# A change to a kernel

A Trainium2 kernel in raw Bass. Each change is traced through the code before it is run; then its result is given, and at the end why.

## The inputs

From the reference program:

~~~python
kernel_name = 'mk_adj_resnorm_d2_adj_r2_546a28'
_drawn_inputs = setup_inputs
def setup_inputs(seed: int=0):
    np.random.seed(seed)
    _w = jnp.asarray
    def _rec_inputs():
        import jax
        import jax.numpy as jnp
        _gk = jax.random.key(seed)
        x = -0.0004776 + 1.001 * jax.random.normal(jax.random.fold_in(_gk, 1), (1354, 512), jnp.float32)
        _a = jax.random.bernoulli(jax.random.fold_in(_gk, 2), 0.00295421, (1354, 1354))
        _a = jnp.logical_or(_a, jnp.eye(1354, dtype=bool))
        _af = _a.astype(jnp.float32)
        adj = _af
        return (x, adj)
    x, adj = _rec_inputs()
    def _L0_gnn_setup():
        import jax, jax.numpy as jnp
        import numpy as np
        N, H, E, HEADS = (1500, 512, 10000, 8)
        DK = H // HEADS
        key = jax.random.key(seed)
        k1, k2, k3, k4 = jax.random.split(key, 4)
        inst_feature = jax.random.normal(k1, (N, H), dtype=jnp.float32)
        rel_pair_index = jax.random.randint(k2, (E, 2), 0, N, dtype=jnp.int64)
        agg = jnp.zeros((N, N), dtype=jnp.float32)
        agg = agg.at[rel_pair_index[:, 0], rel_pair_index[:, 1]].set(1.0)
        agg = agg.at[jnp.arange(N), jnp.arange(N)].set(1.0)
        std = float(np.sqrt(2.0 / (H + DK)))
        Wq = jax.random.normal(k3, (H, H), dtype=jnp.float32) * std
        Wk = jax.random.normal(k4, (H, H), dtype=jnp.float32) * std
        bq = jnp.zeros((H,), dtype=jnp.float32)
        bk = jnp.zeros((H,), dtype=jnp.float32)
        return {'inst_feature': inst_feature, 'aggregator_matrix': agg, 'rel_pair_index': rel_pair_index, 'Wq': Wq, 'bq': bq, 'Wk': Wk, 'bk': bk}
    _L0_gnn_all = _L0_gnn_setup()
    _L0_gnn_in = {k: v for k, v in _L0_gnn_all.items() if k in ('rel_pair_index', 'Wq', 'bq', 'Wk', 'bk')}
    del _L0_gnn_all
    def _L1_gnn_setup():
        import jax, jax.numpy as jnp
        import numpy as np
        N = 4096
        IN_FEATURES = 512
        OUT_FEATURES = 512
        key = jax.random.key(seed)
        k_x, k_adj, k_w, k_b = jax.random.split(key, 4)
        x = jax.random.normal(k_x, (N, IN_FEATURES), dtype=jnp.float32)
        adj = jax.random.uniform(k_adj, (N, N), dtype=jnp.float32)
        stdv = 1.0 / np.sqrt(OUT_FEATURES)
        weight = jax.random.uniform(k_w, (IN_FEATURES, OUT_FEATURES), dtype=jnp.float32, minval=-stdv, maxval=stdv)
        bias = jax.random.uniform(k_b, (OUT_FEATURES,), dtype=jnp.float32, minval=-stdv, maxval=stdv)
        return {'x': x, 'adj': adj, 'weight': weight, 'bias': bias}
    _L1_gnn_all = _L1_gnn_setup()
    _L1_gnn_in = {k: v for k, v in _L1_gnn_all.items() if k in ('weight', 'bias')}
    del _L1_gnn_all
    return {'x': x, 'adj': adj, 'L0_gnn_rel_pair_index': _L0_gnn_in['rel_pair_index'], 'L0_gnn_Wq': _L0_gnn_in['Wq'], 'L0_gnn_bq': _L0_gnn_in['bq'], 'L0_gnn_Wk': _L0_gnn_in['Wk'], 'L0_gnn_bk': _L0_gnn_in['bk'], 'L1_gnn_weight': _L1_gnn_in['weight'], 'L1_gnn_bias': _L1_gnn_in['bias']}
def setup_inputs(seed=0):
    import zlib
    import numpy as np
    out = dict(_drawn_inputs(seed))
    spreads = {'L0_gnn_bq': (0.0, 2.0), 'L0_gnn_bk': (0.0, 2.0)}
    factors = {'L0_gnn_Wq': 40.394, 'L0_gnn_Wk': 46.139, 'L1_gnn_bias': 3.95}
    for name, (base, spread) in spreads.items():
        noise = np.random.default_rng([zlib.crc32(name.encode()), seed]).standard_normal(out[name].shape)
        drawn = base * np.exp(spread * noise) if base else spread * noise
        out[name] = jnp.asarray(drawn.astype(out[name].dtype))
    for name, factor in factors.items():
        out[name] = (out[name] * factor).astype(out[name].dtype)
    return out
~~~

## The kernel

This version passes the check below. Parts that the changes do not touch are left out, as marked.

~~~python
import numpy as np
import concourse.bass as bass
from concourse import mybir
from contextlib import ExitStack
N = 1354
H = 512
E = 10000
HEADS = 8
DK = H // HEADS
P = 128
T = (N + P - 1) // P
LAST = N - (T - 1) * P
NP = T * P
KF = H // P
EP = P
EC = -(-E // EP)
SLOTS = 64
TOP = 8
LOOKED = 47
LEFT = EC - LOOKED
EB = 4
WP = P // 2
WORD_ONE = 2.0 ** -6
LOOKS = (LEFT + EB - 1) // EB
HOT_PARTS = 3
FIRST_PARTS = ((0, 3), (3, 6), (6, 9), (9, T))
WORDS_BEFORE = {2: (2,), 3: (3,), 4: (4,), 5: (5, 6), 6: (7, 8), 7: (9, 10)}
CASTS_AFTER = {0: (4,), 1: (5,), 2: (6,), 3: (7, 8), 4: (9,), 5: (10,)}
LOOKS_IN = {8: (0, 1, 2, 3), 9: (4, 5, 6, 7)}
LOOK_AT = (0, 3, 6, 9)
MIX_ORDER = [(u, k) for k in range(T - 1) for u in range(2)] + [(u, T - 1) for u in range(2)] + [(u, k) for u in range(2, 12) for k in range(T)]
OUT_ORDER = (*range(5), T - 1, *range(5, T - 1))
BIAS_ROW = SLOTS - 1
SPANS = [(0, 512), (512, 1024), (1024, N)]
UNITS = KF * len(SPANS)
HALF = H // 2
LAST_PARTS = ((0, 320), (320, H))
OUTS = 6
EARLY = 2
RING = 3
YS = 4
GW = H + 2
XS = 64.0
WS = 256.0
WQS = 16.0
VS = 2.0 ** 12
TINY = float(np.float32(1e-7))
A0 = float(np.float32(np.exp(-1e-7)))
EPS = 1e-5
FAR = 4096.0
GONE = -1e30
def resnorm_graph(nc, x, adj, pairs, pairs_left, b_qk, w1, b1, adj_t, adj_cols, wq_t, wk_t, adj_diag, out):
    f32, f16, bf16, i32 = mybir.dt.float32, mybir.dt.float16, mybir.dt.bfloat16, mybir.dt.int32
    i16, u8 = mybir.dt.int16, mybir.dt.uint8
    ALU, ACT, AX = mybir.AluOpType, mybir.ActivationFunctionType, mybir.AxisListType
    width = [P] * (T - 1) + [LAST]
    with ExitStack() as ctx:
        def sb(name, shape, dt=f32):
            return ctx.enter_context(nc.sbuf_tensor(name, shape, dt))
        def sem(name):
            return ctx.enter_context(nc.semaphore(name))
        row_dram = nc.dram_tensor("row_dram", [LEFT * EP], f16, kind="Internal").ap()
        col_dram = nc.dram_tensor("col_dram", [LEFT * EP], u8, kind="Internal").ap()
        sums_dram = nc.dram_tensor("sums_dram", [NP, GW], f32, kind="Internal").ap()
        live_map = nc.dram_tensor("live_map", [N, N], f32, kind="Internal").ap()
        live_flat = live_map.rearrange("i (j o) -> (i j) o", o=1)
        adj_flat = adj.rearrange("i (j o) -> (i j) o", o=1)
        x_sb = sb("x_sb", [P, T, H])
        xs = sb("xs", [P, 2, T, H], f16)
        x1s = sb("x1s", [P, 2, T, H], f16)
        adjT = sb("adjT", [P, T, NP], f16)
        stage = sb("stage", [P, RING, NP])
# ... lines 73 to 76 left out
        wraw = sb("wraw", [P, 3 * KF * H])
# ... lines 78 to 88 left out
        stackL = sb("stackL", [P, NP], f16)
        bit_eye = sb("bit_eye", [P, T, WP + 1], f16)
        fold_eye = sb("fold_eye", [P, WP], f16)
        folded = sb("folded", [P, WP], i32)
        fold_in = sb("fold_in", [P, 2, WP], i32)
        table = sb("table", [P, P], f16)
        stackR = sb("stackR", [P, 2, H], f16)
        ident = sb("ident", [P, P])
        ones = sb("ones", [P, P])
        ones16 = sb("ones16", [P, P], f16)
# ... lines 99 to 106 left out
        ed_i = sb("ed_i", [P, EC, 2], i32)
# ... lines 108 to 153 left out
        def take(n):
            nonlocal at
            at += n
            return raw[:, at - n:at]
        EXTRA = SLOTS + 3
# ... lines 159 to 184 left out
        tr = [ctx.enter_context(nc.psum_tensor(f"tr{i}", [P, 512], f32)) for i in range(3)]
        tr16 = [b[:, :].bitcast(f16) for b in tr]
        acc = [ctx.enter_context(nc.psum_tensor(f"acc{i}", [P, 512], f32)) for i in range(5)]
        WORD, PRE, TOT, CMP = 0, EC, EC + TOP, EC + 2 * TOP + 4
        edges_loaded, left_loaded, w1_loaded, wq_loaded, wk_loaded, bias_loaded = map(sem, ("edges_loaded", "left_loaded", "w1_loaded", "wq_loaded", "wk_loaded", "bias_loaded"))
        x_loaded = [sem(f"x_loaded{i}") for i in range(4)]
        adj_loaded = [sem(f"adj_loaded{i}") for i in range(RING)]
        diag_loaded, counts_stored, idx_ready, edges_looked_up = map(sem, ("diag_loaded", "counts_stored", "idx_ready", "edges_looked_up"))
        row_stored, col_stored, row_spread, col_spread = map(sem, ("row_stored", "col_stored", "row_spread", "col_spread"))
        y_stored = [sem(f"y_stored{i}") for i in range(YS)]
        pad_zeroed, consts, slot_consts, late_consts, bit_eye_ready = map(sem, ("pad_zeroed", "consts", "slot_consts", "late_consts", "bit_eye_ready"))
        dve_step, pool_step, edges_split = map(sem, ("dve_step", "pool_step", "edges_split"))
        x_hi, x_lo, w1_hi, w1_lo = map(sem, ("x_hi", "x_lo", "w1_hi", "w1_lo"))
        first_cast, adj_cast, words_done, words_folded, table_ready = map(sem, ("first_cast", "adj_cast", "words_done", "words_folded", "table_ready"))
        first_loaded = [sem(f"first_loaded{i}") for i in range(len(FIRST_PARTS))]
        hot_ready, looked, picked, selected = map(sem, ("hot_ready", "looked", "picked", "selected"))
        sums_done, coefs_ready = map(sem, ("sums_done", "coefs_ready"))
        y_ready, stats_ready, x1_ready, x1_hi, x1_lo = map(sem, ("y_ready", "stats_ready", "x1_ready", "x1_hi", "x1_lo"))
# ... lines 203 to 222 left out
        def rows(ap2d, t):
            return ap2d[t * P:t * P + width[t], :]
        KEYS = 1
        KEY_TURNS = 5
        ROWS = KEYS + T * KEY_TURNS
        HEAD_TURNS = 4
        TAIL = 5 + HEADS * HEAD_TURNS
        ROW_TURNS = TAIL + 9
        HALVES = ROWS + T * ROW_TURNS
        MIX = HALVES + 1
        MIX_TURNS = 2
        FINISHED = MIX + KF * MIX_TURNS
        ROW_STEPS = 8 + HEADS * 11 + 3 + 3
        def overflow(eng):
            eng.wait_ge(count_ready, 1)
            return eng.If(eng.value_load(count_i[0:1, 0:1], min_val=0, max_val=E) > SLOTS)
# ... lines 239 to 252 left out
        def general_pool(pool):
            pool.wait_ge(map_idx_ready, 1)
            pool.wait_ge(map_zeroed, 16 * T)
            for c in range(EC):
                nc.gpsimd.indirect_dma_start(
                    out=live_flat, out_offset=bass.IndirectOffsetOnAxis(ap=ed_idx[0:EP, c:c + 1], axis=0),
                    in_=ones[0:EP, 0:1], in_offset=None, bounds_check=N * N - 1, oob_is_err=False).then_inc(map_marked, 16)
                pool.wait_ge(map_marked, 16 * (c + 1))
            pool.wait_ge(turn, FINISHED)
# ... lines 262 to 312 left out
        def general_act(act):
            A = nc.scalar
# ... lines 315 to 344 left out
        def general_dve(dve):
            V = nc.vector
# ... lines 347 to 349 left out
            def step(ins):
                nonlocal k
                k += 1
                ins.then_inc(general_step, 1)
                dve.wait_ge(general_step, base + k)
# ... lines 355 to 442 left out
        def out_bank(t):
            return (acc[3], tr[1], acc[2], acc[4], acc[0], acc[1])[t % OUTS]
        def last_bank(half):
            return (out_bank(T - 1), tr[0])[half]
        def sum_bank(i):
            return (acc[0], acc[1], tr[2])[i % 3]
        def mix_bank(u):
            return acc[(2, 4, 0, 1)[u % 4]]
        def y4(t):
            return (y if t % 4 < 2 else xd)[:, t % 2, :]
        def edge_slice(n):
            return slice(n * EB * EP, min((n + 1) * EB, LEFT) * EP)
        @block.sync
        def _(sp):
            sp.dma_start(ed_i[:], pairs.rearrange("(p c) two -> p c two", p=EP)).then_inc(edges_loaded, 16)
            for g, (a, b) in enumerate(FIRST_PARTS):
                sp.dma_start(stage[:, 0:2, a * P:b * P],
                             adj_t[0:2].rearrange("t p c -> p t c")[:, :, a * P:b * P]).then_inc(first_loaded[g], 16)
                if g < 3:
                    sp.dma_start(x_sb[:, a:b, :], x[a * P:b * P, :].rearrange("(t p) h -> p t h", p=P)).then_inc(x_loaded[g], 16)
            sp.dma_start(x_sb[:, T - 2, :], rows(x, T - 2)).then_inc(x_loaded[3], 16)
            sp.dma_start(x_sb[0:64, T - 1, :], x[(T - 1) * P:(T - 1) * P + 64, :]).then_inc(x_loaded[3], 16)
            sp.wait_ge(pad_zeroed, 1)
            sp.dma_start(x_sb[64:LAST, T - 1, :], x[(T - 1) * P + 64:N, :]).then_inc(x_loaded[3], 16)
            def load_adj(t):
                if t >= RING + 2:
                    sp.wait_ge(adj_cast, t - RING - 1)
                elif t >= RING:
                    sp.wait_ge(first_cast, len(FIRST_PARTS))
                sp.dma_start(stage[:, t % RING, :], adj_t[t]).then_inc(adj_loaded[t % RING], 16)
            load_adj(2)
            sp.wait_ge(edges_split, 2)
            sp.dma_start(row_dram.rearrange("(c p) -> c p", c=LEFT), row16[:]).then_inc(row_stored, 16)
            sp.dma_start(col_dram.rearrange("(c p) -> c p", c=LEFT), col8[:]).then_inc(col_stored, 16)
            load_adj(3)
            load_adj(4)
            load_adj(5)
            load_adj(6)
            sp.wait_ge(row_stored, 16)
            sp.dma_start(hot[:, :], row_dram.partition_broadcast(P)).then_inc(row_spread, 16)
            load_adj(7)
            sp.wait_ge(col_stored, 16)
            sp.dma_start(cols[:, :], col_dram.partition_broadcast(P)).then_inc(col_spread, 16)
            for t in range(8, T):
                load_adj(t)
            sp.dma_start(bias_row[:, :], b1.rearrange("(o h) -> o h", o=1)).then_inc(bias_row_loaded, 16)
            sp.dma_start(bias_col[:, :, :], b_qk).then_inc(bias_loaded, 16)
            sp.wait_ge(adj_cast, T - 2)
            sp.dma_start(w1_raw, w1.rearrange("(k p) o -> p k o", p=P)).then_inc(w1_loaded, 16)
            sp.dma_start(wT[:, 0], wq_t.rearrange("(k p) o -> p k o", p=P)).then_inc(wq_loaded, 16)
            sp.dma_start(wT[:, 1], wk_t.rearrange("(k p) o -> p k o", p=P)).then_inc(wk_loaded, 16)
            sp.wait_ge(bias_split, 2)
            sp.dma_start(stackR[BIAS_ROW:BIAS_ROW + 1, :, :], bias_hl[:, :, :]).then_inc(biased, 16)
            with overflow(sp):
                general_sp(sp)
            for n, t in enumerate(OUT_ORDER[:-1]):
                sp.wait_ge(z_normed, n + 1)
                sp.dma_start(rows(out, t), y4(n)[0:width[t]]).then_inc(out_stored[n % 4], 16)
            sp.wait_ge(z_normed, T)
            sp.wait_ge(z_half_normed, 1)
            sp.dma_start(rows(out, OUT_ORDER[-1])[0:64, :], y4(T - 1)[0:64, :]).then_inc(last_stored[0], 16)
            for b in range(4):
                sp.wait_ge(out_stored[b], 16 * len(range(b, T - 1, 4)))
            for half in range(2):
                sp.wait_ge(last_stored[half], 16)
        @block.gpsimd
        def _(pool):
            nc.gpsimd.memset(x_sb[64:P, T - 1, :], 0.0).then_inc(pad_zeroed, 1)
            pool.wait_ge(pad_zeroed, 1)
            nc.gpsimd.memset(eps[:], EPS).then_inc(consts, 1)
            nc.gpsimd.memset(ones16[:], 1.0).then_inc(pool_step, 1)
            nc.gpsimd.memset(ones[:], 1.0).then_inc(pool_step, 1)
            nc.gpsimd.memset(ident[:], 0.0).then_inc(pool_step, 1)
            pool.wait_ge(pool_step, 3)
            nc.gpsimd.affine_select(out=fold_eye[:], in_=ones16[:, 0:WP], compare_op=ALU.is_equal, fill=0.0,
                                    base=0, pattern=[[-1, WP]], channel_multiplier=1).then_inc(pool_step, 1)
            pool.wait_ge(pool_step, 4)
            nc.gpsimd.affine_select(out=fold_eye[:], in_=fold_eye[:], compare_op=ALU.not_equal, fill=float(2 ** T),
                                    base=-WP, pattern=[[-1, WP]], channel_multiplier=1).then_inc(consts, 1)
            nc.gpsimd.memset(bit_eye[:, :, WP:WP + 1], 1.0).then_inc(consts, 1)
            nc.gpsimd.iota(row_no[:], pattern=[[P, T]], base=0, channel_multiplier=1,
                           allow_small_or_imprecise_dtypes=True).then_inc(consts, 1)
            nc.gpsimd.affine_select(out=ident[:], in_=ident[:], compare_op=ALU.not_equal, fill=1.0,
                                    base=0, pattern=[[-1, P]], channel_multiplier=1).then_inc(slot_consts, 1)
            nc.gpsimd.affine_select(out=below16[:], in_=ones16[:], compare_op=ALU.is_gt, fill=0.0,
                                    base=0, pattern=[[1, P]], channel_multiplier=-1).then_inc(slot_consts, 1)
            nc.gpsimd.iota(slot_of[:].rearrange("p (a b) -> p a b", a=2), pattern=[[0, 2], [1, SLOTS]], base=0, channel_multiplier=0,
                           allow_small_or_imprecise_dtypes=True).then_inc(slot_consts, 1)
            nc.gpsimd.memset(earlier[:], 1.0).then_inc(late_consts, 1)
            for half in range(2):
                pool.wait_ge(late_consts, 1 + half)
# ... lines 534 to 553 left out
            nc.gpsimd.indirect_dma_start(
                out=xsub, out_offset=None, in_=x,
                in_offset=bass.IndirectOffsetOnAxis(ap=slot_i[:, 0:1], axis=0)).then_inc(xsub_in, 16)
            pool.wait_ge(counts_stored, 16)
            for b in range(YS):
                pool.wait_ge(y_stored[b], 16 * len(range(b, T, YS)))
            nc.gpsimd.indirect_dma_start(
                out=gsub, out_offset=None, in_=sums_dram,
                in_offset=bass.IndirectOffsetOnAxis(ap=slot_i[:, 0:1], axis=0)).then_inc(gsub_in, 16)
            pool.wait_ge(adj_cast, T - 2)
            nc.gpsimd.indirect_dma_start(
                out=col_rows, out_offset=None, in_=adj_cols,
                in_offset=bass.IndirectOffsetOnAxis(ap=slot_i[0:BIAS_ROW, 0:1], axis=0)).then_inc(cols_in, 16)
            pool.wait_ge(ones_laid, 1)
            for rows_in in (cols_in, xsub_in, xobj_in, gsub_in):
                pool.wait_ge(rows_in, 16)
            nc.gpsimd.tensor_copy(stackL[0:BIAS_ROW, 0:N], col_rows).then_inc(cols_laid, 1)
            pool.wait_ge(cols_laid, 1)
            with overflow(pool):
                general_pool(pool)
        @block.scalar
        def _(act):
            def cast_adj(t):
                act.wait_ge(adj_loaded[t % RING], 16 * (t // RING + (t % RING == 2)))
                nc.scalar.copy(adjT[:, :, t * P:(t + 1) * P],
                               stage[:, t % RING, :].rearrange("p (k i) -> p k i", k=T)).then_inc(adj_cast, 1)
            def cast_first(g):
                a, b = FIRST_PARTS[g]
                act.wait_ge(first_loaded[g], 16)
                nc.scalar.copy(adjT[:, a:b, 0:2 * P].rearrange("p k (t i) -> p t k i", t=2),
                               stage[:, 0:2, a * P:b * P].rearrange("p t (k i) -> p t k i", i=P)).then_inc(first_cast, 1)
            def root(s, floor):
                return nc.scalar.activation(s[:, 10:11], s[:, 7:8], ACT.Sqrt, bias=floor)
            def high_x(g):
                act.wait_ge(x_loaded[g], 16 if g < 3 else 48)
                for t in range(*FIRST_PARTS[g]):
                    nc.scalar.mul(xs[:, 0, t, :], x_sb[:, t, :], XS).then_inc(x_hi, 1)
            act.dma_start(left_i, pairs_left).then_inc(left_loaded, 16)
            act.dma_start(aii_all, adj_diag).then_inc(diag_loaded, 16)
            act.wait_ge(consts, 1)
            nc.scalar.activation(table_loader[:, 0:1], eps[:], ACT.Sqrt)
            act.wait_ge(consts, 2)
            for k in range(T):
                nc.scalar.mul(bit_eye[:, k, 0:WP], fold_eye[:], WORD_ONE * 2 ** k).then_inc(bit_eye_ready, 1)
            for g in range(len(FIRST_PARTS)):
                cast_first(g)
                high_x(g)
            cast_adj(2)
            cast_adj(3)
            for i in range(T):
                act.wait_ge(moments_ready, i + 1)
# ... lines 605 to 620 left out
            def mix_high(u):
                i, j = SPANS[u // KF]
                act.wait_ge(mix_done, u + 1)
                nc.scalar.mul(mix[:, 0, u % KF, i:j], mix_bank(u)[:, 0:j - i], 1.0 / XS).then_inc(mix_hi, 1)
# ... lines 625 to 684 left out
        def _(dve):
            steps = 0
            def step(ins):
                nonlocal steps
                steps += 1
                ins.then_inc(dve_step, 1)
                dve.wait_ge(dve_step, steps)
            V = nc.vector
            dve.wait_ge(edges_loaded, 16)
            e_i, e, o2, eok = ed_i[0:EP], ed[0:EP], ok2[0:EP], ed_ok[0:EP]
            step(V.tensor_copy(e, e_i))
            step(V.tensor_scalar(o2, e, 0.0, float(N), ALU.is_lt, ALU.mult))
# ... lines 697 to 704 left out
            def edge_keys():
                step(V.tensor_tensor(eok, e[:, :, 0], e[:, :, 1], ALU.not_equal))
                step(V.tensor_tensor(eok, eok, ein, ALU.mult))
                step(V.scalar_tensor_tensor(ed_key[0:EP], e[:, :, 0], 2048.0, e[:, :, 1], ALU.mult, ALU.add))
                step(V.scalar_tensor_tensor(ed_key[0:EP], ed_key[0:EP], 1.0, eok, ALU.add, ALU.mult))
            def split_left():
                dve.wait_ge(left_loaded, 16)
                step(V.tensor_copy(left, left_i))
                step(V.tensor_scalar(left_n.bitcast(f32), left, 0.0, float(N), ALU.is_lt, ALU.mult))
                step(V.tensor_tensor(left, left, left_n.bitcast(f32), ALU.add))
                step(V.tensor_copy(left_n, left))
                step(V.tensor_scalar(left_n, left_n, P - 1, None, ALU.bitwise_and))
                V.tensor_copy(row16[:], left_n[:, :, 0]).then_inc(edges_split, 1)
                V.tensor_copy(col8[:], left_n[:, :, 1]).then_inc(edges_split, 1)
            def edge_bits():
                whole, block_no = ed_n[0:EP, LOOKED:EC], ed_block[0:EP, LOOKED:EC]
                step(V.tensor_copy(whole, e[:, LOOKED:EC, 1]))
                step(V.tensor_scalar(block_no, whole, 7, 15, ALU.logical_shift_right, ALU.bitwise_and))
                step(V.tensor_scalar(block_no, block_no, 127, 1 << 23, ALU.add, ALU.mult))
                step(V.tensor_copy(ed_bit[0:EP, LOOKED:EC], block_no.bitcast(f32)))
            def split_x(t):
                dve.wait_ge(x_hi, t + 1)
                V.scalar_tensor_tensor(xs[:, 1, t, :], x_sb[:, t, :], XS, xs[:, 0, t, :],
                                       ALU.mult, ALU.subtract).then_inc(x_lo, 1)
            def fold(i):
                bank, new = tr[i % 2], fold_in[:, i % 2, :]
                dve.wait_ge(words_done, i + 1)
                V.tensor_copy(counts[:, i, 0:1], bank[:, WP:WP + 1]).then_inc(dve_step, 1)
                V.tensor_scalar(folded[:] if i == 0 else new, bank[:, 0:WP], 1.0 / WORD_ONE, None, ALU.mult).then_inc(words_folded, 1)
                if i:
                    dve.wait_ge(words_folded, i + 1)
                    V.tensor_tensor(folded[:], folded[:], new, ALU.bitwise_or).then_inc(dve_step, 1)
                nonlocal steps
                steps += 2 if i else 1
            def coefs(ts):
                dve.wait_ge(dve_step, steps)
                col = slice(ts[0], ts[-1] + 1)
                step(V.scalar_tensor_tensor(gain[:, col], counts[:, col, 0], XS, two_c0[:, col], ALU.mult, ALU.add))
                step(V.reciprocal(gain[:, col], gain[:, col]))
                step(V.tensor_tensor(inv[:, col], gain[:, col], neg_c0[:, col], ALU.mult))
                step(V.tensor_scalar(inv[:, col], inv[:, col], 1.0, None, ALU.add))
                V.scalar_tensor_tensor(eps_row[:, col], inv[:, col], EPS, inv[:, col], ALU.mult, ALU.mult).then_inc(coefs_ready, len(ts))
            def moments(s, v):
                step(V.bn_stats(s[:, 0:6], v))
                return V.bn_aggr(s[:, 6:8], s[:, 0:6])
            def scale_shift(s):
                step(V.reciprocal(s[:, 8:9], s[:, 10:11]))
                return V.tensor_scalar(s[:, 9:10], s[:, 6:7], -1.0, s[:, 8:9], ALU.mult, ALU.mult)
            def hot_part(n):
                a, b = LEFT * EP * n // HOT_PARTS, LEFT * EP * (n + 1) // HOT_PARTS
                dve.wait_ge(row_spread, 16)
                V.tensor_scalar(hot[:, a:b], hot[:, a:b], row_no[:, 0:1], None, ALU.is_equal).then_inc(hot_ready, 1)
            def pick(n):
                dve.wait_ge(looked, n + 1)
                dve.wait_ge(col_spread, 16)
                part, bank = edge_slice(n), tr[n % 2]
                V.scalar_tensor_tensor(hot[:, part], cols[:, part], row_no[:, 0:1], bank[:, 0:part.stop - part.start],
                                       ALU.is_equal, ALU.mult).then_inc(picked, 1)
            def mix_low(u):
                i, j = SPANS[u // KF]
                dve.wait_ge(mix_hi, u + 1)
                V.scalar_tensor_tensor(mix[:, 1, u % KF, i:j], mix_bank(u)[:, 0:j - i], 1.0 / XS, mix[:, 0, u % KF, i:j],
                                       ALU.mult, ALU.subtract).then_inc(mix_lo, 1)
            fits = slot[:, 8:9]
            dve.wait_ge(consts, 4)
            dve.wait_ge(diag_loaded, 16)
            step(V.tensor_copy(counts[:, :, 1], aii_all))
            step(V.tensor_scalar(neg_c0, aii_all, XS, -XS / A0, ALU.mult, ALU.add))
            step(V.tensor_scalar(two_c0, neg_c0, -2.0, None, ALU.mult))
            split_left()
            for t in range(T):
                split_x(t)
            for t in range(2):
                fold(t)
            coefs((0, 1))
            edge_keys()
            edge_bits()
            def add_sums(i):
                dve.wait_ge(sums_done, i + 1)
                dve.wait_ge(coefs_ready, i + 1)
                if i >= YS:
                    dve.wait_ge(x1_ready, i - YS + 1)
                    dve.wait_ge(y_stored[i % YS], 16 * (i // YS))
                V.scalar_tensor_tensor(y4(i), sum_bank(i)[:, :], gain[:, i:i + 1], x_sb[:, i, :],
                                       ALU.mult, ALU.add).then_inc(y_ready, 1)
                dve.wait_ge(y_ready, i + 1)
                if i >= 2:
                    dve.wait_ge(x1_ready, i - 1)
                moments(st[:, i % 2], y4(i)).then_inc(moments_ready, 1)
            def scale_shift_of(i):
                dve.wait_ge(root_ready, i + 1)
                scale_shift(st[:, i % 2]).then_inc(stats_ready, 1)
            def low_x1(i):
                dve.wait_ge(x1_hi, i + 1)
                V.scalar_tensor_tensor(x1s[:, 1, i, :], x_sb[:, i, :], XS, x1s[:, 0, i, :],
                                       ALU.mult, ALU.subtract).then_inc(x1_lo, 1)
# ... lines 801 to 804 left out
            def left_candidates():
                dve.wait_ge(selected, 1)
                step(V.tensor_copy(word, acc[3][0:EP, WORD:WORD + LEFT]))
                step(V.tensor_tensor(word, word, bit, ALU.bitwise_and))
                step(V.scalar_tensor_tensor(left_cand, word, 0.0, ekey[:, LOOKED:EC], ALU.is_gt, ALU.mult))
                step(V.max(left_key, left_cand))
                step(V.tensor_copy(left_i8[:, 0], left_key))
                step(V.tensor_scalar(left_i8[:, 1], left_i8[:, 0], 11, None, ALU.logical_shift_right))
                step(V.tensor_scalar(left_i8[:, 2], left_i8[:, 0], 2047, None, ALU.bitwise_and))
                step(V.scalar_tensor_tensor(pos[0:EP, 0], left_i8[:, 1], float(N), left_i8[:, 2], ALU.mult, ALU.add))
                V.tensor_scalar(ti[:, 3], pos[0:EP, 0], -1.0, 0.0, ALU.add, ALU.max).then_inc(top_ready, 1)
            def left_over():
                step(V.scalar_tensor_tensor(ed_junk[0:EP, LOOKED:EC], left_cand, 0.0, ones[0:EP, 0:LEFT], ALU.is_gt, ALU.mult, accum_out=many[0:EP]))
                step(V.tensor_scalar(many[0:EP], many[0:EP], float(TOP), FAR, ALU.is_gt, ALU.mult))
# ... lines 819 to 834 left out
            def many_candidates():
                step(V.scalar_tensor_tensor(ed_junk[0:EP, 0:LOOKED + TOP], cand[:, 0:LOOKED + TOP], 0.0, ones[0:EP, 0:LOOKED + TOP],
                                            ALU.is_gt, ALU.mult, accum_out=some[0:EP]))
                V.tensor_scalar(many16[0:EP], some[0:EP], many[0:EP], float(TOP), ALU.add, ALU.is_gt).then_inc(many_ready, 1)
# ... lines 839 to 871 left out
            def low_weights(n, ks):
                dve.wait_ge(wqk_hi_ready, n + 1)
                for k in ks:
                    V.scalar_tensor_tensor(wqk_lo[n][:, k], wT[:, n, k], WQS, wqk_hi[n][:, k], ALU.mult, ALU.subtract).then_inc(wqk_lo_ready, 1)
            left_over()
            V.memset(mix[:, :, :, N:NP], 0.0)
            low_weights(0, range(0, 2))
            low_x1(T - 1)
# ... lines 880 to 1051 left out
            def finish_stats(t):
                dve.wait_ge(z_root, t + 1)
                scale_shift(st[:, t % 2]).then_inc(z_stats, 1)
# ... lines 1055 to 1086 left out
        def _(pe):
            mm = nc.tensor.matmul
            def keep_warm(n):
                for _ in range(n):
                    mm(tr[2][:, 0:P], ones16[:], ones16[:], start=True, stop=True)
            def words(t, ks):
                for k in ks:
                    last = mm(tr[t % 2][:, 0:WP + 1], adjT[:, k, t * P:(t + 1) * P], bit_eye[:, k, :], start=(k == 0), stop=(k == T - 1))
                if ks[-1] == T - 1:
                    last.then_inc(words_done, 1)
            def all_words(t):
                pe.wait_ge(adj_cast, t - 1)
                pe.wait_ge(words_folded, t - 1)
                words(t, range(T))
            def sum_neighbours(i, ks, halves):
                for k in ks:
                    for half in halves:
                        last = mm(sum_bank(i)[:, :], adjT[0:width[k], k, i * P:(i + 1) * P], xs[0:width[k], half, k, :],
                                  start=(k == 0 and half == 0), stop=(k == T - 1 and half == 1))
                    if k == T - 1 and half == 1:
                        last.then_inc(sums_done, 1)
            def look(n):
                part = edge_slice(n)
                if n == 0:
                    pe.wait_ge(words_folded, T)
                    pe.wait_ge(table_ready, 1)
                pe.wait_ge(hot_ready, -(-part.stop * HOT_PARTS // (LEFT * EP)))
                if n >= 2:
                    pe.wait_ge(picked, n - 1)
                mm(tr[n % 2][:, 0:part.stop - part.start], table[:], hot[:, part], start=True, stop=True).then_inc(looked, 1)
            pe.wait_ge(consts, 4)
            keep_warm(72)
            pe.wait_ge(bit_eye_ready, T)
            for g, (a, b) in enumerate(FIRST_PARTS):
                ks = range(a, b)
                pe.wait_ge(first_cast, g + 1)
                for t in range(2):
                    words(t, ks)
                for k in ks:
                    pe.wait_ge(x_hi, k + 1)
                    for i in range(2):
                        sum_neighbours(i, (k,), (0,))
                for k in ks:
                    pe.wait_ge(x_lo, k + 1)
                    for i in range(2):
                        sum_neighbours(i, (k,), (1,))
            def select(n):
                pe.wait_ge(picked, n + 1)
                for c in range(n * EB, min((n + 1) * EB, LEFT)):
                    last = mm(acc[3][0:EP, WORD + c:WORD + c + 1], hot[:, c * EP:(c + 1) * EP], ones16[:, 0:1], start=True, stop=True)
                if n == LOOKS - 1:
                    last.then_inc(selected, 1)
            for i in range(2, T):
                for t in WORDS_BEFORE.get(i, ()):
                    all_words(t)
                if i >= 3:
                    pe.wait_ge(y_ready, i - 2)
                looks = LOOKS_IN.get(i, ())
                for n, (a, b) in enumerate(zip(LOOK_AT, LOOK_AT[1:] + (T,))):
                    if looks:
# ... lines 1147 to 1151 left out
            def mix_rows(first, last):
                for u, k in MIX_ORDER[first:last]:
                    i, j = SPANS[u // KF]
                    f = u % KF
                    if k == 0 and 2 <= u < 4:
                        pe.wait_ge(y_ready, T - 3 + u)
                    elif k == 0 and u >= 4:
                        pe.wait_ge(mix_lo, u - 3)
                    if u == 0:
# ... lines 1161 to 1192 left out
            def project(bank, n, rows_T):
                hi, lo = wqk_hi[n], wqk_lo[n]
                for o in range(KF):
                    for k in range(KF):
                        for m, (w, a) in enumerate(((hi, 0), (hi, 1), (lo, 0))):
                            last = mm(bank[:, o * SLOTS:(o + 1) * SLOTS], w[:, k, o * P:(o + 1) * P],
                                      rows_T[:, a, k * SLOTS:(k + 1) * SLOTS], start=(k == 0 and m == 0), stop=(k == KF - 1 and m == 2))
                return last
# ... lines 1201 to 1234 left out
            def weigh(bank, n, columns):
                t = OUT_ORDER[n]
                for k in range(KF):
                    for m, (a, b) in enumerate(((0, 0), (0, 1), (1, 0))):
                        last = mm(bank, mix[:, a, k, t * P:(t + 1) * P], whl[:, b, k, columns], start=(k == 0 and m == 0), stop=False)
                return last
# ... lines 1241 to 1249 left out
            def correct(bank, n, columns):
                t = OUT_ORDER[n]
                if n == 0:
                    pe.wait_ge(cols_laid, 1)
                    pe.wait_ge(low_ready, 1)
                    pe.wait_ge(right_hi, 2)
                    pe.wait_ge(right_lo, 2)
                    pe.wait_ge(biased, 16)
                for half in range(2):
                    last = mm(bank, stackL[:, t * P:(t + 1) * P], stackR[:, half, columns], start=False, stop=(half == 1))
                last.then_inc(out_done, 1)
# ... lines 1261 to 1273 left out
_INS = ['x', 'adj', 'pairs', 'pairs_left', 'L0_gnn_b_qk', 'L1_gnn_weight', 'L1_gnn_bias', 'adj_T', 'adj_cols', 'L0_gnn_Wq_T', 'L0_gnn_Wk_T', 'adj_diag']
# ... lines 1275 to 1282 left out
    pairs = np.zeros((EP * EC, 2), given.dtype)
# ... lines 1284 to 1291 left out
def kernel(**inputs):
# ... lines 1293 to 1299 left out
    for name in _INS:
        a = _np.ascontiguousarray(inputs[name])
        arrays[f"in_{name}"] = a
        args.append(nc.dram_tensor(f"in_{name}", a.shape, _mybir.dt.from_np(a.dtype), kind="ExternalInput").ap())
    args.append(nc.dram_tensor("out_0", (N, H), _mybir.dt.float32, kind="ExternalOutput").ap())
# ... lines 1305 to 1308 left out
~~~

## The check

Each version is built for the chip and then run in the instruction-level simulator with its race detector on. The run must end, and the outputs must be finite and agree with the reference within bounds. A version can fail by a data race, a semaphore race, a deadlock, NaN or inf, wrong values, a read of memory that it has not written, or a refusal by the build. The simulator fills memory that was never written with NaN and refuses most reads of bytes that still belong to an earlier tile.

## Change 1, to the kernel above

~~~diff
--- before.py
+++ after.py
@@ -23,9 +23,12 @@
 WORD_ONE = 2.0 ** -6
 LOOKS = (LEFT + EB - 1) // EB
 HOT_PARTS = 3
-FIRST_PARTS = ((0, 3), (3, 6), (6, 9), (9, T))
-WORDS_BEFORE = {2: (2,), 3: (3,), 4: (4,), 5: (5, 6), 6: (7, 8), 7: (9, 10)}
+HEAD = 3
+FIRST_PARTS = ((0, 1), (1, 2), (2, 4), (4, 6), (6, 8), (8, T))
+SPARE = 3
+WORDS_BEFORE = {3: (3,), 4: (4,), 5: (5, 6), 6: (7, 8), 7: (9, 10)}
 CASTS_AFTER = {0: (4,), 1: (5,), 2: (6,), 3: (7, 8), 4: (9,), 5: (10,)}
+WARM = 34
 LOOKS_IN = {8: (0, 1, 2, 3), 9: (4, 5, 6, 7)}
 LOOK_AT = (0, 3, 6, 9)
 MIX_ORDER = [(u, k) for k in range(T - 1) for u in range(2)] + [(u, T - 1) for u in range(2)] + [(u, k) for u in range(2, 12) for k in range(T)]
@@ -89,6 +92,7 @@
         stackL = sb("stackL", [P, NP], f16)
         bit_eye = sb("bit_eye", [P, T, WP + 1], f16)
         fold_eye = sb("fold_eye", [P, WP], f16)
+        powers = sb("powers", [P, T], f16)
         folded = sb("folded", [P, WP], i32)
         fold_in = sb("fold_in", [P, 2, WP], i32)
         table = sb("table", [P, P], f16)
@@ -187,12 +191,13 @@
         acc = [ctx.enter_context(nc.psum_tensor(f"acc{i}", [P, 512], f32)) for i in range(5)]
         WORD, PRE, TOT, CMP = 0, EC, EC + TOP, EC + 2 * TOP + 4
         edges_loaded, left_loaded, w1_loaded, wq_loaded, wk_loaded, bias_loaded = map(sem, ("edges_loaded", "left_loaded", "w1_loaded", "wq_loaded", "wk_loaded", "bias_loaded"))
-        x_loaded = [sem(f"x_loaded{i}") for i in range(4)]
-        adj_loaded = [sem(f"adj_loaded{i}") for i in range(RING)]
+        x_loaded = [sem(f"x_loaded{i}") for i in range(len(FIRST_PARTS))]
+        adj_loaded = [sem(f"adj_loaded{i}") for i in range(SPARE + RING)]
         diag_loaded, counts_stored, idx_ready, edges_looked_up = map(sem, ("diag_loaded", "counts_stored", "idx_ready", "edges_looked_up"))
         row_stored, col_stored, row_spread, col_spread = map(sem, ("row_stored", "col_stored", "row_spread", "col_spread"))
         y_stored = [sem(f"y_stored{i}") for i in range(YS)]
         pad_zeroed, consts, slot_consts, late_consts, bit_eye_ready = map(sem, ("pad_zeroed", "consts", "slot_consts", "late_consts", "bit_eye_ready"))
+        ones_ready, powers_ready = map(sem, ("ones_ready", "powers_ready"))
         dve_step, pool_step, edges_split = map(sem, ("dve_step", "pool_step", "edges_split"))
         x_hi, x_lo, w1_hi, w1_lo = map(sem, ("x_hi", "x_lo", "w1_hi", "w1_lo"))
         first_cast, adj_cast, words_done, words_folded, table_ready = map(sem, ("first_cast", "adj_cast", "words_done", "words_folded", "table_ready"))
@@ -445,7 +450,14 @@
         def last_bank(half):
             return (out_bank(T - 1), tr[0])[half]
         def sum_bank(i):
-            return (acc[0], acc[1], tr[2])[i % 3]
+            return (acc[0], acc[1], tr[2], acc[4])[i % 4]
+        def word_bank(i):
+            return acc[2] if i == 2 else tr[i % 2]
+        def adj_room(t):
+            if t < HEAD + SPARE:
+                return t - HEAD, wraw[:, (t - HEAD) * NP:(t - HEAD + 1) * NP], 16
+            place = (t - HEAD - SPARE) % RING
+            return SPARE + place, stage[:, place, :], 16 * ((t - HEAD - SPARE) // RING + 1)
         def mix_bank(u):
             return acc[(2, 4, 0, 1)[u % 4]]
         def y4(t):
@@ -454,29 +466,27 @@
             return slice(n * EB * EP, min((n + 1) * EB, LEFT) * EP)
         @block.sync
         def _(sp):
-            sp.dma_start(ed_i[:], pairs.rearrange("(p c) two -> p c two", p=EP)).then_inc(edges_loaded, 16)
             for g, (a, b) in enumerate(FIRST_PARTS):
-                sp.dma_start(stage[:, 0:2, a * P:b * P],
-                             adj_t[0:2].rearrange("t p c -> p t c")[:, :, a * P:b * P]).then_inc(first_loaded[g], 16)
-                if g < 3:
-                    sp.dma_start(x_sb[:, a:b, :], x[a * P:b * P, :].rearrange("(t p) h -> p t h", p=P)).then_inc(x_loaded[g], 16)
-            sp.dma_start(x_sb[:, T - 2, :], rows(x, T - 2)).then_inc(x_loaded[3], 16)
-            sp.dma_start(x_sb[0:64, T - 1, :], x[(T - 1) * P:(T - 1) * P + 64, :]).then_inc(x_loaded[3], 16)
+                sp.dma_start(stage[:, 0:HEAD, a * P:b * P],
+                             adj_t[0:HEAD].rearrange("t p c -> p t c")[:, :, a * P:b * P]).then_inc(first_loaded[g], 16)
+                full = min(b, T - 1)
+                sp.dma_start(x_sb[:, a:full, :], x[a * P:full * P, :].rearrange("(t p) h -> p t h", p=P)).then_inc(x_loaded[g], 16)
+            sp.dma_start(x_sb[0:64, T - 1, :], x[(T - 1) * P:(T - 1) * P + 64, :]).then_inc(x_loaded[-1], 16)
             sp.wait_ge(pad_zeroed, 1)
-            sp.dma_start(x_sb[64:LAST, T - 1, :], x[(T - 1) * P + 64:N, :]).then_inc(x_loaded[3], 16)
+            sp.dma_start(x_sb[64:LAST, T - 1, :], x[(T - 1) * P + 64:N, :]).then_inc(x_loaded[-1], 16)
             def load_adj(t):
-                if t >= RING + 2:
-                    sp.wait_ge(adj_cast, t - RING - 1)
-                elif t >= RING:
+                place, room, _ = adj_room(t)
+                if t >= HEAD + SPARE + RING:
+                    sp.wait_ge(adj_cast, t - RING - HEAD + 1)
+                elif t == HEAD + SPARE:
                     sp.wait_ge(first_cast, len(FIRST_PARTS))
-                sp.dma_start(stage[:, t % RING, :], adj_t[t]).then_inc(adj_loaded[t % RING], 16)
-            load_adj(2)
+                sp.dma_start(room, adj_t[t]).then_inc(adj_loaded[place], 16)
+            load_adj(3)
+            load_adj(4)
+            load_adj(5)
             sp.wait_ge(edges_split, 2)
             sp.dma_start(row_dram.rearrange("(c p) -> c p", c=LEFT), row16[:]).then_inc(row_stored, 16)
             sp.dma_start(col_dram.rearrange("(c p) -> c p", c=LEFT), col8[:]).then_inc(col_stored, 16)
-            load_adj(3)
-            load_adj(4)
-            load_adj(5)
             load_adj(6)
             sp.wait_ge(row_stored, 16)
             sp.dma_start(hot[:, :], row_dram.partition_broadcast(P)).then_inc(row_spread, 16)
@@ -487,7 +497,7 @@
                 load_adj(t)
             sp.dma_start(bias_row[:, :], b1.rearrange("(o h) -> o h", o=1)).then_inc(bias_row_loaded, 16)
             sp.dma_start(bias_col[:, :, :], b_qk).then_inc(bias_loaded, 16)
-            sp.wait_ge(adj_cast, T - 2)
+            sp.wait_ge(adj_cast, T - HEAD)
             sp.dma_start(w1_raw, w1.rearrange("(k p) o -> p k o", p=P)).then_inc(w1_loaded, 16)
             sp.dma_start(wT[:, 0], wq_t.rearrange("(k p) o -> p k o", p=P)).then_inc(wq_loaded, 16)
             sp.dma_start(wT[:, 1], wk_t.rearrange("(k p) o -> p k o", p=P)).then_inc(wk_loaded, 16)
@@ -507,21 +517,25 @@
                 sp.wait_ge(last_stored[half], 16)
         @block.gpsimd
         def _(pool):
-            nc.gpsimd.memset(x_sb[64:P, T - 1, :], 0.0).then_inc(pad_zeroed, 1)
-            pool.wait_ge(pad_zeroed, 1)
+            nc.gpsimd.memset(ones16[:], 1.0).then_inc(ones_ready, 1)
             nc.gpsimd.memset(eps[:], EPS).then_inc(consts, 1)
-            nc.gpsimd.memset(ones16[:], 1.0).then_inc(pool_step, 1)
-            nc.gpsimd.memset(ones[:], 1.0).then_inc(pool_step, 1)
-            nc.gpsimd.memset(ident[:], 0.0).then_inc(pool_step, 1)
-            pool.wait_ge(pool_step, 3)
+            for k in range(T):
+                nc.gpsimd.memset(powers[:, k:k + 1], WORD_ONE * 2 ** k).then_inc(powers_ready, 1)
+            pool.wait_ge(ones_ready, 1)
             nc.gpsimd.affine_select(out=fold_eye[:], in_=ones16[:, 0:WP], compare_op=ALU.is_equal, fill=0.0,
                                     base=0, pattern=[[-1, WP]], channel_multiplier=1).then_inc(pool_step, 1)
-            pool.wait_ge(pool_step, 4)
+            pool.wait_ge(pool_step, 1)
             nc.gpsimd.affine_select(out=fold_eye[:], in_=fold_eye[:], compare_op=ALU.not_equal, fill=float(2 ** T),
                                     base=-WP, pattern=[[-1, WP]], channel_multiplier=1).then_inc(consts, 1)
             nc.gpsimd.memset(bit_eye[:, :, WP:WP + 1], 1.0).then_inc(consts, 1)
             nc.gpsimd.iota(row_no[:], pattern=[[P, T]], base=0, channel_multiplier=1,
                            allow_small_or_imprecise_dtypes=True).then_inc(consts, 1)
+            pool.wait_ge(consts, 4)
+            nc.gpsimd.memset(x_sb[64:P, T - 1, :], 0.0).then_inc(pad_zeroed, 1)
+            pool.wait_ge(pad_zeroed, 1)
+            nc.gpsimd.memset(ones[:], 1.0).then_inc(pool_step, 1)
+            nc.gpsimd.memset(ident[:], 0.0).then_inc(pool_step, 1)
+            pool.wait_ge(pool_step, 3)
             nc.gpsimd.affine_select(out=ident[:], in_=ident[:], compare_op=ALU.not_equal, fill=1.0,
                                     base=0, pattern=[[-1, P]], channel_multiplier=1).then_inc(slot_consts, 1)
             nc.gpsimd.affine_select(out=below16[:], in_=ones16[:], compare_op=ALU.is_gt, fill=0.0,
@@ -560,7 +574,7 @@
             nc.gpsimd.indirect_dma_start(
                 out=gsub, out_offset=None, in_=sums_dram,
                 in_offset=bass.IndirectOffsetOnAxis(ap=slot_i[:, 0:1], axis=0)).then_inc(gsub_in, 16)
-            pool.wait_ge(adj_cast, T - 2)
+            pool.wait_ge(adj_cast, T - HEAD)
             nc.gpsimd.indirect_dma_start(
                 out=col_rows, out_offset=None, in_=adj_cols,
                 in_offset=bass.IndirectOffsetOnAxis(ap=slot_i[0:BIAS_ROW, 0:1], axis=0)).then_inc(cols_in, 16)
@@ -574,31 +588,28 @@
         @block.scalar
         def _(act):
             def cast_adj(t):
-                act.wait_ge(adj_loaded[t % RING], 16 * (t // RING + (t % RING == 2)))
-                nc.scalar.copy(adjT[:, :, t * P:(t + 1) * P],
-                               stage[:, t % RING, :].rearrange("p (k i) -> p k i", k=T)).then_inc(adj_cast, 1)
+                place, room, landed = adj_room(t)
+                act.wait_ge(adj_loaded[place], landed)
+                nc.scalar.copy(adjT[:, :, t * P:(t + 1) * P], room.rearrange("p (k i) -> p k i", k=T)).then_inc(adj_cast, 1)
             def cast_first(g):
                 a, b = FIRST_PARTS[g]
                 act.wait_ge(first_loaded[g], 16)
-                nc.scalar.copy(adjT[:, a:b, 0:2 * P].rearrange("p k (t i) -> p t k i", t=2),
-                               stage[:, 0:2, a * P:b * P].rearrange("p t (k i) -> p t k i", i=P)).then_inc(first_cast, 1)
+                nc.scalar.copy(adjT[:, a:b, 0:HEAD * P].rearrange("p k (t i) -> p t k i", t=HEAD),
+                               stage[:, 0:HEAD, a * P:b * P].rearrange("p t (k i) -> p t k i", i=P)).then_inc(first_cast, 1)
             def root(s, floor):
                 return nc.scalar.activation(s[:, 10:11], s[:, 7:8], ACT.Sqrt, bias=floor)
             def high_x(g):
-                act.wait_ge(x_loaded[g], 16 if g < 3 else 48)
+                act.wait_ge(x_loaded[g], 16 if g < len(FIRST_PARTS) - 1 else 48)
                 for t in range(*FIRST_PARTS[g]):
                     nc.scalar.mul(xs[:, 0, t, :], x_sb[:, t, :], XS).then_inc(x_hi, 1)
+            act.dma_start(ed_i[:], pairs.rearrange("(p c) two -> p c two", p=EP)).then_inc(edges_loaded, 16)
             act.dma_start(left_i, pairs_left).then_inc(left_loaded, 16)
             act.dma_start(aii_all, adj_diag).then_inc(diag_loaded, 16)
             act.wait_ge(consts, 1)
             nc.scalar.activation(table_loader[:, 0:1], eps[:], ACT.Sqrt)
-            act.wait_ge(consts, 2)
-            for k in range(T):
-                nc.scalar.mul(bit_eye[:, k, 0:WP], fold_eye[:], WORD_ONE * 2 ** k).then_inc(bit_eye_ready, 1)
             for g in range(len(FIRST_PARTS)):
                 cast_first(g)
                 high_x(g)
-            cast_adj(2)
             cast_adj(3)
             for i in range(T):
                 act.wait_ge(moments_ready, i + 1)
@@ -690,6 +701,10 @@
                 ins.then_inc(dve_step, 1)
                 dve.wait_ge(dve_step, steps)
             V = nc.vector
+            dve.wait_ge(consts, 2)
+            dve.wait_ge(powers_ready, T)
+            V.tensor_tensor(bit_eye[:, :, 0:WP], fold_eye[:, :].unsqueeze(1).broadcast_to([P, T, WP]),
+                            powers[:, :].unsqueeze(2).broadcast_to([P, T, WP]), ALU.mult).then_inc(bit_eye_ready, 1)
             dve.wait_ge(edges_loaded, 16)
             e_i, e, o2, eok = ed_i[0:EP], ed[0:EP], ok2[0:EP], ed_ok[0:EP]
             step(V.tensor_copy(e, e_i))
@@ -727,7 +742,7 @@
                 V.scalar_tensor_tensor(xs[:, 1, t, :], x_sb[:, t, :], XS, xs[:, 0, t, :],
                                        ALU.mult, ALU.subtract).then_inc(x_lo, 1)
             def fold(i):
-                bank, new = tr[i % 2], fold_in[:, i % 2, :]
+                bank, new = word_bank(i), fold_in[:, i % 2, :]
                 dve.wait_ge(words_done, i + 1)
                 V.tensor_copy(counts[:, i, 0:1], bank[:, WP:WP + 1]).then_inc(dve_step, 1)
                 V.tensor_scalar(folded[:] if i == 0 else new, bank[:, 0:WP], 1.0 / WORD_ONE, None, ALU.mult).then_inc(words_folded, 1)
@@ -771,14 +786,20 @@
             step(V.tensor_copy(counts[:, :, 1], aii_all))
             step(V.tensor_scalar(neg_c0, aii_all, XS, -XS / A0, ALU.mult, ALU.add))
             step(V.tensor_scalar(two_c0, neg_c0, -2.0, None, ALU.mult))
+            for t in range(2):
+                split_x(t)
             split_left()
-            for t in range(T):
+            for t in range(2, 5):
                 split_x(t)
-            for t in range(2):
+            edge_keys()
+            for t in range(5, 7):
+                split_x(t)
+            edge_bits()
+            for t in range(7, T):
+                split_x(t)
+            for t in range(HEAD):
                 fold(t)
-            coefs((0, 1))
-            edge_keys()
-            edge_bits()
+            coefs(range(HEAD))
             def add_sums(i):
                 dve.wait_ge(sums_done, i + 1)
                 dve.wait_ge(coefs_ready, i + 1)
@@ -1088,14 +1109,14 @@
             mm = nc.tensor.matmul
             def keep_warm(n):
                 for _ in range(n):
-                    mm(tr[2][:, 0:P], ones16[:], ones16[:], start=True, stop=True)
+                    mm(acc[4][:, 0:P], ones16[:], ones16[:], start=True, stop=True)
             def words(t, ks):
                 for k in ks:
-                    last = mm(tr[t % 2][:, 0:WP + 1], adjT[:, k, t * P:(t + 1) * P], bit_eye[:, k, :], start=(k == 0), stop=(k == T - 1))
+                    last = mm(word_bank(t)[:, 0:WP + 1], adjT[:, k, t * P:(t + 1) * P], bit_eye[:, k, :], start=(k == 0), stop=(k == T - 1))
                 if ks[-1] == T - 1:
                     last.then_inc(words_done, 1)
             def all_words(t):
-                pe.wait_ge(adj_cast, t - 1)
+                pe.wait_ge(adj_cast, t - HEAD + 1)
                 pe.wait_ge(words_folded, t - 1)
                 words(t, range(T))
             def sum_neighbours(i, ks, halves):
@@ -1114,21 +1135,22 @@
                 if n >= 2:
                     pe.wait_ge(picked, n - 1)
                 mm(tr[n % 2][:, 0:part.stop - part.start], table[:], hot[:, part], start=True, stop=True).then_inc(looked, 1)
-            pe.wait_ge(consts, 4)
-            keep_warm(72)
-            pe.wait_ge(bit_eye_ready, T)
+            pe.wait_ge(ones_ready, 1)
+            keep_warm(WARM)
+            pe.wait_ge(consts, 3)
+            pe.wait_ge(bit_eye_ready, 1)
             for g, (a, b) in enumerate(FIRST_PARTS):
                 ks = range(a, b)
                 pe.wait_ge(first_cast, g + 1)
-                for t in range(2):
+                for t in range(HEAD):
                     words(t, ks)
                 for k in ks:
                     pe.wait_ge(x_hi, k + 1)
-                    for i in range(2):
+                    for i in range(HEAD):
                         sum_neighbours(i, (k,), (0,))
                 for k in ks:
                     pe.wait_ge(x_lo, k + 1)
-                    for i in range(2):
+                    for i in range(HEAD):
                         sum_neighbours(i, (k,), (1,))
             def select(n):
                 pe.wait_ge(picked, n + 1)
@@ -1136,11 +1158,11 @@
                     last = mm(acc[3][0:EP, WORD + c:WORD + c + 1], hot[:, c * EP:(c + 1) * EP], ones16[:, 0:1], start=True, stop=True)
                 if n == LOOKS - 1:
                     last.then_inc(selected, 1)
-            for i in range(2, T):
+            for i in range(HEAD, T):
                 for t in WORDS_BEFORE.get(i, ()):
                     all_words(t)
-                if i >= 3:
-                    pe.wait_ge(y_ready, i - 2)
+                if i >= 4:
+                    pe.wait_ge(y_ready, i - 3)
                 looks = LOOKS_IN.get(i, ())
                 for n, (a, b) in enumerate(zip(LOOK_AT, LOOK_AT[1:] + (T,))):
                     if looks:
@@ -1153,8 +1175,8 @@
                 for u, k in MIX_ORDER[first:last]:
                     i, j = SPANS[u // KF]
                     f = u % KF
-                    if k == 0 and 2 <= u < 4:
-                        pe.wait_ge(y_ready, T - 3 + u)
+                    if k == 0 and 1 <= u < 4:
+                        pe.wait_ge(y_ready, T - 4 + u)
                     elif k == 0 and u >= 4:
                         pe.wait_ge(mix_lo, u - 3)
                     if u == 0:
~~~

### Trace

1. Hunks in order.
 - Constants: `HEAD = 3`, six `FIRST_PARTS`, `SPARE = 3`, `WARM = 34`, and `WORDS_BEFORE` loses key 2.
 - New SBUF `powers` [P, 11] f16. `x_loaded` and `adj_loaded` become six semaphores each, with `ones_ready` and `powers_ready` new.
 - `sum_bank` rotates over acc0, acc1, tr2, acc4. `word_bank(2)` is acc2. `adj_room` places t=3..5 in `wraw` and the rest in `stage`.
 - SP: head loads of three tiles, x by group, `load_adj` waits, `T - HEAD`.
 - Pool: constants reordered; `pad_zeroed`, `ones` and `ident` come after `consts` 4.
 - ACT: the `ed_i` load moves here, the `bit_eye` build leaves, `cast_adj(2)` leaves.
 - DVE: one `bit_eye` multiply, a reordered `split_x`, `edge_keys` and `edge_bits` earlier, three head folds.
 - PE: warm-up in acc4, head over three tiles, `y_ready` waits `i - 3` and `T - 4 + u`.

2. Head loads. T=11, NP=1408. Groups are (0,1), (1,2), (2,4), (4,6), (6,8), (8,11). Each fills `stage[:, 0:3, a*P:b*P]`, which fits the three rows of `stage`. For x, `full` is 1, 2, 4, 6, 8, 10. The last semaphore receives 16 for tiles 8 and 9, 16 for partitions 0-63 of tile 10 and 16 for partitions 64-73: 48, as `high_x` asks. The other groups receive 16. Every increment must land before 48, so no partial completion can satisfy it.

3. `adj_room`. t=3,4,5 use `wraw` columns 0..4224 of 6144, semaphores 0,1,2 at 16. t=6,7,8 use stage places 0,1,2, semaphores 3,4,5 at 16. t=9,10 use places 0,1, semaphores 3,4 at 32. Could t=6 overwrite a head tile still being cast? It waits `first_cast` 6, and 7 and 8 follow on SP. t=9 waits `adj_cast` 9-3-3+1=4, casts 3,4,5,6, so place 0 has been read. t=10 waits 5, which includes cast 7. These loads are safe.

4. `wraw` looks like a weight buffer by name and size (3*KF*H). The weight loads sit behind `sp.wait_ge(adj_cast, T - HEAD)` = 8, and casts 3..10 are exactly eight. The same total guards `col_rows`. Whether another view of `wraw` is live early lies in the left-out definitions, so that stays unread.

5. Can SP stall in a ring? It issues loads 3..5 and waits `edges_split` 2. DVE reaches `split_left` after `split_x(0)` and `split_x(1)`, needing `x_hi` 2 from ACT, needing groups 0 and 1, already issued. `pad_zeroed` needs only Pool. Load 9 needs cast 6, which `CASTS_AFTER[2]` places after moments 2, fed by head sums. Cast 10 follows moments 5, fed by sum 5, which precedes the words of 9 and 10 at i=7. No cycle appears.

6. Pool constants. `consts` reads 1 after eps, 2 after `fold_eye`, 3 after the `bit_eye` column, 4 after `row_no`. ACT waits 1 for eps, DVE waits 2 for `fold_eye`, PE waits 3 for the column, and DVE later waits 4 for `row_no`. All increments are attached to instructions of one engine, whose queue the Trainium skill's "PSUM — Partial Sum Buffer" page calls strict FIFO. Its GPSIMD page warns that consecutive Pool instructions do not synchronise the cores with each other. The Pool reads of `ones16` wait on `ones_ready`, those of `fold_eye` on `pool_step` 1 and those of `ident` on `pool_step` 3. The printed `pool_step` total falls from 4 to 3, and every printed wait matches it. An unseen Pool line using that semaphore cannot be judged.

7. `bit_eye`. DVE multiplies [P, 11, 64] views with step 0 of `fold_eye` and `powers`, after `consts` 2 and `powers_ready` 11. All operands are SBUF and start at partition 0. The largest product is 2048 * 16 = 32768, below the fp16 limit, and every nonzero value is a power of two. Could this race with the column memset at element 64 of each 65-element row? DVE writes elements 0..63 only, so the bytes are disjoint. PE waits both `consts` 3 and `bit_eye_ready` 1.

8. `ones` is written later than before. DVE's `consts` 4 no longer covers it. Its printed DVE readers are `left_over` and `many_candidates`, far after the looks. An edge to DVE must come through `slot_consts`, `late_consts` or the Pool lookups, all behind `pool.wait_ge(pool_step, 3)`. The exact wait is in left-out `top_candidates` or its surroundings; `edge_keys` and `edge_bits` do not read `ones`.

9. DVE order. `fold(0)` adds one to `steps`; `fold(1)` and `fold(2)` add two each. `fold(2)` ORs into `folded` just after `fold(1)` did, without waiting `dve_step`. Is that stale? It waits `words_folded` 3, raised by its own `tensor_scalar`, which follows that OR in the engine's FIFO and completes after it. The VectorE warning concerns the immediately preceding instruction; here a copy and a scalar op with a waited completion stand between. `coefs(range(3))` waits `steps`, then adds 3 to `coefs_ready`.

10. Word banks. Head words use tr0, tr1, acc2; head sums use acc0, acc1, tr2. No two open groups share a bank, so `start=True` clears nothing foreign. `all_words(3)` waits `adj_cast` 1 and `words_folded` 2: tr1's tile 1 is folded. t=4 waits 3 for tile 0; t=5 waits 4 for tile 3; t=10 waits 9 for tile 8. acc2 is next used by mix u=0, long after `look(0)` waited `words_folded` 11.

11. Sum banks. i=3 goes to acc4, used before only by PE's warm-up. i=4 waits `y_ready` 1 for acc0's sum 0; i=7 waits 4 for sum 3; i=10 waits 7 for sum 6 in tr2. Last tenants: acc4 has 7, acc0 has 8, acc1 has 9, tr2 has 10.

12. Mix banks are acc2, acc4, acc0, acc1. u=1 waits `y_ready` 8 (sum 7), u=2 waits 9 (sum 8), u=3 waits 10 (sum 9), all exact. tr2 is now read by y 10, previously by y 8. Could a later tr2 user lack an order? The mix of tile 10 needs x1 of tile 10, made from y 10, and `mix_low` follows on DVE. Part of `mix_rows` and the code after it is left out, so a tr2 user earlier than that cannot be excluded, nor is one shown.

13. The left-out DVE loop takes its folds from `WORDS_BEFORE`. Keys 0, 1 and 8 upward were already absent, and tile 2 is now folded in the head. `coefs_ready` therefore reaches 3 before tile 3 is added.

14. Weighing. No printed line shows a fault. The riskiest new access is the use of acc4 for sums 3 and 7, closed by `pe.wait_ge(y_ready, T - 4 + u)` at u=1. The remaining doubt is in unseen aliases of `wraw`, tr2 and the ordering of `ones`. The forecast is a pass.

Verdict before the run: it passes the check (chance of passing: 82 in 100).

### Result

The version failed with a data race.

~~~text
RaceCondition: Single-core race (core 0)
READ(ones) without proper synchronization with prior op WRITE(ones) which is Pool instruction #24, but this READ is only synchronized with Pool instructions through #23.
Prior Instruction I-222 :  PL Memset wait:S[pad_zeroed]>=1 out=[dt.float32@ones_set:[[128, 128], [1, 128]]] mode=Const constant=1065353216  update:S[pool_step]++1
Current Instruction I-1558 : DVE TensorScalarPtr out=[dt.float32@ed_junk_set+47:[[79, 128], [1, 32]], dt.float32@many_set:[[1, 128], [1, 1]]] in=[dt.float32@ed_cand_set+47:[[79, 128], [1, 32]], 0, dt.float32@ones_set:[[128, 128], [1, 32]]] op0=AluOpType.is_gt reverse0=False op1=AluOpType.mult reverse1=False apply_transpose=False is_tensor_scalar_addr=False is_scalar_tensor_tensor=True is_tensor_tensor_scan=False negate_second_output=False  update:S[dve_step]++1
~~~

## Trying a fix

The message pairs Pool instruction #24, the `ones` memset that raises `pool_step`, with the DVE read in `left_over()`, I-1558. DVE is ordered only through #23, likely the `pad_zeroed` memset, reached through the last x load, ACT and `x_hi`. Before the change, `ones` was written and `pool_step` 3 waited before `consts` could reach 4, so `dve.wait_ge(consts, 4)` covered it. Moving that memset behind Pool's own wait for `consts` 4 removed the edge. `many_candidates()` reads `ones` too. The repair tried here gives DVE a wait that counts the memset. `pool_step` reaches 1 at the first `fold_eye` select, 2 at `ones`, 3 at `ident`. One wait for 3 after `coefs(range(HEAD))` precedes both printed readers; a wait inside `left_over()` would leave any earlier call uncovered.

~~~diff
--- before.py
+++ after.py
@@ -801,4 +801,5 @@
                 fold(t)
             coefs(range(HEAD))
+            dve.wait_ge(pool_step, 3)
             def add_sums(i):
                 dve.wait_ge(sums_done, i + 1)
~~~

A count of 3 includes the `ones` memset, and later DVE readers follow the wait. Pool reaches that count without needing DVE, so no cycle arises. Any unseen later `pool_step` increment follows Pool's own wait for 3 and is ordered after the counted ones. Engines that proceed from `y_ready` or `moments_ready` inherit the order. The main doubt is a second fault behind this one, in an unseen alias of `wraw` or an unseen user of tr2, acc4 or acc2. Chance of passing: 77 in 100.

The patched version passed the check.

The run confirms that the added `dve.wait_ge(pool_step, 3)` supplies the missing edge; nothing was run on a chip. The patch cures the fault and keeps the later place of the `ones` memset. It also makes DVE wait for the `ident` memset, and earlier than the printed reads of `ones` need; directly before `left_over()` is a later place, if no unseen reader comes first. "Likely" for #23 is a guess.

## Why change 1 failed

The deciding rule comes from the message and the Trainium skill's overview page: engines synchronise only through semaphores, so a write on Pool is ordered before a read on DVE only by an increment at or after the write that DVE, directly or through another engine, waits for. Before the change, DVE's wait for `consts` 4 was that edge.

On a chip the missing edge is real, but the memset is issued early and the read comes after adjacency sums and looks; stale data is unlikely in time, yet nothing printed forbids it. No chip run shows it.

The trace in hindsight. Step 8 went wrong. It saw that "DVE's `consts` 4 no longer covers it" and named `left_over` as a reader, then let the matter go with "An edge to DVE must come through `slot_consts`, `late_consts` or the Pool lookups". No such wait was quoted. The printed DVE waits up to `left_over()` are on `consts`, `x_hi`, `words_done`, `looked`, `selected` and the like; none is on `pool_step`, and the edge was assumed from the reader being "far after the looks", which is distance in time, not order. Listing the semaphores raised at or after the `ones` memset, and asking which of them a printed line ahead of `left_over()` awaits, on DVE or on PE or ACT, gives none. For the left-out lines the message answers: it finds this read ordered only through Pool instruction #23, one before the memset. The patched version adds one such wait.

Step 6 checked `pool_step` only on Pool and did not ask which other engine had lost its order with `ones`; its reading of the `consts` counts stands. Step 14 was wrong that no printed line shows a fault and wrong in its forecast; it listed the order of `ones` as a doubt but ranked `acc4` above it.

To carry over. When a change moves an initialising write past the increment that other engines wait on, take each reader on another engine and name the semaphore raised at or after the new place that it awaits, directly or through another engine; a late position in the program is not an edge.
